# A change to a kernel

A Trainium2 kernel in raw Bass. Each change is traced through the code before it is run; then its result is given, and at the end why.

## The inputs

From the reference program:

~~~python
kernel_name = 'mk_decoder_postln_d1_seqx_r4_9ef18f'
~~~

The reference program's inputs, by name, type and shape:

~~~text
x: float32 [16, 128, 256]
ctx_1024: float32 [16, 128, 256]
L0_attn_wq_lin: float32 [256, 256]
L0_attn_bq_lin: float32 [256]
L0_attn_wk_lin: float32 [256, 256]
L0_attn_bk_lin: float32 [256]
L0_attn_wv_lin: float32 [256, 256]
L0_attn_bv_lin: float32 [256]
L0_attn_wq_loc: float32 [256, 256]
L0_attn_bq_loc: float32 [256]
L0_attn_wk_loc: float32 [256, 256]
L0_attn_bk_loc: float32 [256]
L0_attn_wv_loc: float32 [256, 256]
L0_attn_bv_loc: float32 [256]
L0_attn_wo: float32 [256, 256]
L0_attn_bo: float32 [256]
L0_attn_wg1: float32 [768, 256]
L0_attn_bg1: float32 [256]
L0_attn_wg2: float32 [256, 256]
L0_attn_bg2: float32 [256]
L0_attn_rel_bias: float32 [129, 16]
L0_attn_ln_g: float32 [256]
L0_attn_ln_b: float32 [256]
L0_xattn_Wq: float32 [256, 256]
L0_xattn_Wk: float32 [256, 256]
L0_xattn_Wv: float32 [256, 256]
L0_xattn_Wo: float32 [256, 256]
L0_ffn_router_weight: float32 [32, 256]
L0_ffn_router_bias: float32 [32]
L0_ffn_gate_w: float32 [32, 128, 256]
L0_ffn_up_w: float32 [32, 128, 256]
L0_ffn_down_w: float32 [32, 256, 128]
L0_ffn_shared_gate_w: float32 [256, 256]
L0_ffn_shared_up_w: float32 [256, 256]
L0_ffn_shared_down_w: float32 [256, 256]
~~~

## The kernel

This version passes the check below. Parts that the changes do not touch are left out, as marked.

~~~python
from contextlib import ExitStack
import concourse.bass as bass
import numpy as np
from concourse import mybir
F32 = mybir.dt.float32
F16 = mybir.dt.float16
ALU = mybir.AluOpType
ACT = mybir.ActivationFunctionType
AX_X = mybir.AxisListType.X
U32 = mybir.dt.uint32
P = 128
D = 256
KT = D // P
NB = 16
NH = 16
HD = D // NH
HALF = 32
NG = 4
GH = NH // NG
# ... lines 20 to 24 left out
EI = 128
# ... lines 26 to 40 left out
C_WG1, C_WG2, C_WO = 1536, 2304, 2560
W1COLS = 2816
C_XQ, C_XK, C_XV, C_XO = 0, 256, 512, 768
# ... lines 44 to 54 stand in the diff
    return [2 * g, 2 * g + 1, NH // 2 + 2 * g, NH // 2 + 2 * g + 1]
def wait(eng, sem, value):
    if not isinstance(value, int) or value > 0:
        eng.wait_ge(sem, value)
# ... lines 59 to 66 left out
    def wait(self, pe, use, n):
        i = n + self.lags[use]
        for order in self.orders:
            k = order.index(use) if use in order else 0
            while use in order and i + k // len(order) >= 0:
                k -= 1
                prev = order[k % len(order)]
                tile = i + k // len(order) - self.lags[prev]
                if 0 <= tile < NB:
                    pe.wait_ge(self.emptied[prev], self.reads.get(prev, 1) * (tile + 1))
                    break
def at(n):
    return bass.ds(n, 1)
def decoder_kernel(nc, x, ctx_t, wcat, vecs, rowvecs, rel_bias, consts, masks, experts, rbias_d, out):
    es = ExitStack()
    with es:
# ... lines 83 to 85 left out
        def sem(name):
            stage_sems.append(nc.alloc_semaphore(name=name))
            return stage_sems[-1]
        banks = [es.enter_context(nc.psum_tensor(f"bank{i}", [P, 512], F32)) for i in range(8)]
        xs = sb("xs", [P, NB, D])
        hT = sb("hT", [P, NB, 2, KT, P], F16)
        w2_hi = sb("w2_hi", [P, KT, W2COLS], F16)
        w2_lo = sb("w2_lo", [P, KT, W2COLS], F16)
        ident = sb("ident", [P, P])
        par = sb("par", [P, 2])
        vec = sb("vec", [P, NVEC])
# ... lines 97 to 103 stand in the diff
        w_lo_done, w_lo_late = sem("w_lo_done"), sem("w_lo_late")
        parq_ready, bo_ready = sem("parq_ready"), sem("bo_ready")
        setup = sem("setup")
        halfbg_ready = sem("halfbg_ready")
        pad_set, padded = sem("pad_set"), sem("padded")
        x_rows = nc.dram_tensor("x_rows", ((NE * BLOCKS + 1) * P, RW), U32, kind="Internal").ap()
        y_rows = nc.dram_tensor("y_rows", (NDEST, D), F32, kind="Internal").ap()
        x_tiles = x.rearrange("b p d -> p b d")
        w_tiles = wcat.rearrange("(k p) c -> p k c", p=P)
        lasting = len(stage_sems)
        with ExitStack() as st:
            def s1(name, shape, dt=F32):
                return sb(name, shape, dt, st)
            w_hi = s1("w_hi", [P, KT, W1COLS], F16)
            w_lo = s1("w_lo", [P, KT, W1COLS], F16)
            w_parts = ((w_hi, w2_hi), (w_lo, w2_lo))
            wst = s1("wst", [P, WB, KT, WCHUNK])
            rel = s1("rel", [P, NG, GH, P])
            rows = s1("rows", [P, 5 * D])
# ... lines 123 to 135 left out
            share, bo2 = s1("share", [P, P], F16), s1("bo2", [P, 2 * D], F16)
# ... lines 137 to 168 left out
            def wait_split(eng, c):
                if c >= NPROJ:
                    eng.wait_ge(w_lo_late, c - NPROJ + 1)
                else:
                    wait(eng, w_lo_done, c + 1)
            def pieces_at(i, table):
                return table.get(i, ())
            o_bank, shared_banks = banks[4], banks[0:4] + banks[5:8]
            LAGS = {"PJ3": 3, "P0": 4, "PJ4": 2, "P1": 4, "KV0": 4, "KV1": 4, "PJ1": 3, "TT": 5, "WO": 7, "S0": 3, "S1": 3, "S2": 3,
                    "S3": 3, "Z2": 6, "P2": 4, "PJ2": 2, "PJ5": 2, "T": 0, "P3": 4, "Z1": 5, "NUM": 4}
            ORDERS = [["PJ4", "S3"],
                      ["KV0", "WO", "Z2", "Z1"],
                      ["S2", "NUM"],
                      ["PJ1", "PJ2", "P3"],
                      ["P0", "S0", "PJ5"],
                      ["P1", "S1", "T"],
                      ["PJ3", "KV1", "TT", "P2"]]
# ... lines 186 to 189 left out
            wait_turn = Turns(ORDERS, LAGS, {"Z1": 2, "Z2": 2, "PJ1": 2, "PJ3": 2, "PJ4": 2, "PJ5": 2}, emptied).wait
            k_bank = room["PJ5"][:, 0:KT * P].rearrange("p (k t) -> p k t", k=KT)
# ... lines 192 to 207 left out
            mixa, mixb, mixhi_r, mixlo_r = sem("mixa"), sem("mixb"), sem("mixhi_r"), sem("mixlo_r")
            ln2_stat, ln2_mv, ln2_var, ln2_rstd = sem("ln2_stat"), sem("ln2_mv"), sem("ln2_var"), sem("ln2_rstd")
            x1_ready = sem("x1_ready")
# ... lines 211 to 232 stand in the diff
                    pool.memset(padrow[:, D:D + 1], PAD_DEST).then_inc(pad_set, 1)
                    pool.memset(padrow[:].bitcast(F32)[:, D + 1:D + 2], 0.0).then_inc(pad_set, 1)
                    pool.memset(neghalf[:], -0.5).then_inc(setup, 1)
                    pool.memset(share[:], 2.0 / P).then_inc(setup, 1)
                    pool.memset(vlin[:, :, D:D + 1], 1.0).then_inc(setup, 1)
# ... lines 238 to 245 stand in the diff
                        cs = slice(col, col + width)
                        pool.tensor_tensor(w_parts[1][t][:, :, cs], wst[:, c % WB, :, 0:width], w_parts[0][t][:, :, cs], ALU.subtract
                                           ).then_inc(w_lo_late, 1)
# ... lines 249 to 256 left out
                    def hTlo(n):
                        if live(n):
                            pool.wait_ge(hThi_ready, n + 1)
                            pool.tensor_tensor(hT[:, n, 1], hTf[:, n % 2], hT[:, n, 0], ALU.subtract).then_inc(hTlo_ready, 1)
# ... lines 261 to 268 left out
                    def ma(n):
                        if live(n):
# ... lines 271 to 273 left out
                            pool.tensor_tensor(gt[:, s], gt[:, s], ldif[:, s], ALU.mult).then_inc(mixa, 1)
# ... lines 275 to 288 left out
                    def ld(n):
                        if live(n):
# ... lines 291 to 293 left out
                            pool.tensor_tensor(ldif[:, s], lwTf[:, s, 0:2], lwTf[:, s, 2:4], ALU.subtract).then_inc(ldif_r, 1)
                    def lwlo(n):
                        if live(n):
# ... lines 297 to 299 left out
                            pool.tensor_tensor(lwT_lo[:, s], lwTf[:, s], lwT_hi[:, s], ALU.subtract).then_inc(lwlo_r, 1)
                    def mlo(n):
                        if live(n):
# ... lines 303 to 306 left out
                            pool.tensor_tensor(mix_lo[:, s], mix[:, s], mix_hi[:, s], ALU.subtract).then_inc(mixlo_r, 1)
                    def kqn(n):
                        if live(n):
                            s = n % 2
                            pool.wait_ge(emptied["PJ1"], 2 * n + 1)
                            pool.wait_ge(emptied["PJ3"], 2 * (n + 1))
                            wait(pool, kq_ex, n - 1)
                            pool.tensor_scalar(kq_neg[:, s], kq[:, s], 0.0, None, ALU.min).then_inc(kq_min, 1)
                    def z1lo(n):
                        if live(n):
# ... lines 317 to 319 left out
                            pool.tensor_tensor(z1_lo[:, s], z1f[:, s], z1_hi[:, s], ALU.subtract).then_inc(z1lo_r, 1)
                    def vlo(n):
                        if live(n):
# ... lines 323 to 325 left out
                            pool.tensor_tensor(vloc_lo[:, s, :, 0:HD], vloc[:, s].rearrange("p (h d) -> p h d", h=NH), vloc_hi[:, s, :, 0:HD],
                                               ALU.subtract).then_inc(vlo_r, 1)
                    def xn_(n):
                        if live(n):
# ... lines 330 to 332 left out
                            pool.tensor_scalar(xn[:, s], xs[:, n], mv[:, s, 0:1], rstd[:, s], ALU.subtract, ALU.mult).then_inc(xn_ready, 1)
                    def x1(n):
                        if live(n):
                            s = n % 2
                            pool.wait_ge(ln2_rstd, n + 1)
                            pool.tensor_scalar(xs[:, n], yt[:, s], mv2[:, s, 0:1], rstd2[:, s], ALU.subtract, ALU.mult).then_inc(x1_ready, 1)
# ... lines 339 to 345 left out
                    for i in range(NB + 8):
# ... lines 347 to 361 left out
                        for c in pieces_at(i, POOL_PIECES):
                            low_part(c)
                @block.scalar
                def _(act):
                    def high_part(c):
# ... lines 367 to 376 stand in the diff
                            wait(act, hTlo_ready, n - 1)
                            for k in range(KT):
# ... lines 379 to 386 left out
                    def vhi(n):
                        if live(n):
                            s = n % 2
                            act.wait_ge(emptied["PJ2"], n + 1)
# ... lines 391 to 398 left out
                    def qhi(n):
                        if live(n):
                            act.wait_ge(filled["PJ4"], n + 1)
                            wait(act, sc_ps[NG - 1], n - 1)
                            for k in range(KT):
                                act.activation(q_hi[:, n % 2, k], room["PJ4"][:, k * P:(k + 1) * P], ACT.Identity,
                                               bias=vec[:, V_BQLOC + k:V_BQLOC + k + 1]).then_inc(qhi_r, 1)
                    def kfh(n):
                        if live(n):
                            act.wait_ge(filled["PJ5"], n + 1)
                            wait(act, parq_ready, 1 - n)
# ... lines 410 to 418 left out
                    def exps(n, g):
                        if live(n):
                            act.wait_ge(sc_part[g], (GH - 1) * (n + 1))
                            act.wait_ge(sc_rd[g], n + 1)
                            for j in range(GH):
                                done = act.activation(sc[:, g, j], sc[:, g, j], ACT.Exp, bias=mn[:, n % 2, g, j:j + 1], scale=-1.0)
                            done.then_inc(sc_exp[g], 1)
# ... lines 426 to 452 left out
                            wait(act, filled["Z2"], n - 1)
                            act.activation(z1_hi[:, n % 2], z1f[:, n % 2], ACT.Copy).then_inc(z1hi_r, 1)
# ... lines 455 to 460 stand in the diff
                                act.activation(gt[:, n % 2, k], room["Z2"][:, k * P:(k + 1) * P], ACT.Tanh,
                                               bias=halfbg2[:, k:k + 1], scale=0.5).then_inc(emptied["Z2"], 1)
                    for i in range(NB + 6):
# ... lines 464 to 483 left out
                        for c in pieces_at(i, ACT_PIECES):
                            high_part(c)
                @block.vector
                def _(dve):
                    def low_part(c):
                        t, col, width = W_PIECES[c]
                        dve.wait_ge(w_hi_done, c + 1)
# ... lines 491 to 515 stand in the diff
                            wait(dve, xn_ready, n - 1)
                            dve.bn_aggr(mv[:, s], stats[:, s]).then_inc(ln_mv, 1)
# ... lines 518 to 533 stand in the diff
                        if live(n):
                            dve.wait_ge(filled["PJ3"], n + 1)
                            wait(dve, filled["NUM"], n - 1)
                            for k in range(KT):
                                dve.tensor_scalar(kq[:, n % 2, D + k * P:D + (k + 1) * P], room["PJ3"][:, k * P:(k + 1) * P],
                                                  vec[:, V_BQLIN + k:V_BQLIN + k + 1], None, ALU.add).then_inc(emptied["PJ3"], 1)
# ... lines 540 to 544 left out
                    def qlo(n):
                        if live(n):
# ... lines 547 to 549 left out
                            for k in range(KT):
                                dve.scalar_tensor_tensor(q_lo[:, s, k], room["PJ4"][:, k * P:(k + 1) * P], vec[:, V_BQLOC + k:V_BQLOC + k + 1],
                                                         q_hi[:, s, k], ALU.add, ALU.subtract).then_inc(emptied["PJ4"], 1)
                    def kfl(n):
                        if live(n):
# ... lines 555 to 557 left out
                            for b in range(2):
                                dve.scalar_tensor_tensor(k_lo[:, s, :, b], k_bank, parq[:, b:b + 1], k_hi[:, s, :, b], ALU.mult, ALU.subtract
                                                         ).then_inc(emptied["PJ5"], 1)
# ... lines 561 to 566 stand in the diff
                                dve.tensor_tensor_reduce(
                                    out=sc[:, g, j], in0=sc_bank[g][:, j * P:(j + 1) * P], in1=rel[:, g, j],
                                    scale=-1.0, scalar=-NEG, op0=ALU.add, op1=ALU.min, accum_out=mn[:, n % 2, g, j:j + 1]
                                ).then_inc(sc_rd[g] if j == GH - 1 else sc_part[g], 1)
                    def p_low(n, g):
                        if live(n):
                            dve.wait_ge(pThi_r[g], n + 1)
                            wait(dve, pv_ps, NG * n + g - 1)
                            dve.tensor_tensor(pT_lo[:, g % 2], pT_bank[g][:].rearrange("p (h k) -> p h k", h=GH), pT_hi[:, g % 2],
                                              ALU.subtract).then_inc(pT_rd[g], 1)
# ... lines 577 to 581 left out
                    def lw1(n):
                        if live(n):
# ... lines 584 to 586 left out
                            dve.tensor_tensor(lw[:, s, 1].rearrange("p (h d) -> p h d", h=NH), o_heads[:, :, 0:HD],
                                              rsum[:, s].unsqueeze(2).to_broadcast([P, NH, HD]), ALU.mult).then_inc(pv_rd, 1)
                    def lw0(n):
                        if live(n):
# ... lines 591 to 599 left out
                            dve.tensor_scalar(lw[:, s, 0], room["NUM"][:, 0:D], rden[:, s], None, ALU.mult).then_inc(emptied["NUM"], 1)
                    def yt_(n):
                        if live(n):
# ... lines 603 to 605 left out
                            dve.scalar_tensor_tensor(yt[:, s], xs[:, n], 4.0, room["WO"][:, 0:D], ALU.mult, ALU.add).then_inc(emptied["WO"], 1)
# ... lines 607 to 615 left out
                    for i in range(NB + 8):
# ... lines 617 to 631 left out
                        lw0(i - 5)
                        rs(i - 5)
                        p_low(i - 4, 0)
# ... lines 635 to 646 stand in the diff
                            pe.wait_ge(emptied["PJ4"], 2 * (n + 1))
                            pe.wait_ge(emptied["PJ5"], 2 * (n + 1))
                            for j in range(NG):
                                wait_turn(pe, f"S{j}", n)
                            for m in range(KT):
                                for t, (qq, kk) in enumerate(((q_hi, k_hi), (q_hi, k_lo), (q_lo, k_hi))):
                                    for j in range(NG):
                                        r = slice(32 * j, 32 * j + 32)
                                        done = pe.matmul(sc_bank[j][:, m * 2 * P:(m + 1) * 2 * P], qq[r, s, m],
                                                         kk[r, s, m].rearrange("p b t -> p (b t)"), start=t == 0, stop=t == 2)
                                        if m == KT - 1 and t == 2:
                                            done.then_inc(sc_ps[j], 1)
# ... lines 659 to 665 left out
                    def weighted(n, g):
                        if live(n):
# ... lines 668 to 672 left out
                            for j, h in enumerate(group_heads(g)):
                                for t, (pp, vv) in enumerate(((pT_hi, vloc_hi), (pT_hi, vloc_lo), (pT_lo, vloc_hi))):
                                    last = pe.matmul(o_bank[:, h * (HD + 1):(h + 1) * (HD + 1)], pp[:, g % 2, j], vv[:, s, h],
                                                     start=t == 0, stop=t == 2)
                            last.then_inc(pv_ps, 1)
# ... lines 678 to 683 stand in the diff
                                for k in range(KT):
                                    last = pe.matmul(room[u][:, 0:width], hT[:, n, hp, k], w[:, k, col:col + width], start=t == 0, stop=t == 5)
                                    t += 1
                            last.then_inc(filled[u], 1)
# ... lines 688 to 693 stand in the diff
                            for m in range(KT):
                                if bias:
                                    pe.matmul(room[u][:, m * P:(m + 1) * P], bo2[:, D + m * P:D + (m + 1) * P], share[:], start=True, stop=False)
                                t = 0
                                for w, hp in ((w_hi, 0), (w_lo, 0), (w_hi, 1)):
                                    for k in range(KT):
                                        last = pe.matmul(room[u][:, m * P:(m + 1) * P], w[:, k, col + m * P:col + (m + 1) * P], hT[:, n, hp, k],
# ... lines 701 to 710 left out
                    def kv(n):
                        if live(n):
                            s = n % 2
                            pe.wait_ge(kq_ready, n + 1)
                            pe.wait_ge(emptied["PJ1"], 2 * (n + 1))
# ... lines 716 to 738 left out
                    def gate1(n):
                        if live(n):
                            s = n % 2
                            wait_turn(pe, "Z1", n)
                            if n == 0:
                                pe.wait_ge(w_lo_late, N1 - NPROJ)
                            pe.wait_ge(lwlo_r, n + 1)
                            for m in range(KT):
                                t = 0
                                for w, hp in ((w_hi, 0), (w_lo, 0), (w_hi, 1)):
                                    for k in range(6):
                                        part = (lwT_hi, lwT_lo)[hp][:, s, k] if k < 4 else hT[:, n, hp, k - 4]
                                        col = C_WG1 + (k // 2) * D + m * P
                                        last = pe.matmul(room["Z1"][:, m * P:(m + 1) * P], w[:, k % 2, col:col + P], part, start=t == 0, stop=t == 17)
# ... lines 753 to 767 left out
                    def out_proj(n):
                        if live(n):
# ... lines 770 to 775 stand in the diff
                                for k in range(KT):
                                    last = pe.matmul(room["WO"][:, 0:D], m_[:, s, k], w[:, k, C_WO:C_WO + D], start=False, stop=t == 5)
                                    t += 1
                            last.then_inc(filled["WO"], 1)
                    for i in range(NB + 7):
                        weighted(i - 5, 2)
                        feature_major(i - 3, "PJ3", C_QLIN)
                        transposed(i - 4, 0)
                        feature_major(i - 2, "PJ4", C_QLOC)
# ... lines 785 to 787 left out
                        token_major(i - 3, "PJ1", C_KVLIN, 2 * D)
# ... lines 789 to 794 left out
                        token_major(i - 2, "PJ2", C_VLOC, D)
                        weighted(i - 4, 1)
                        feature_major(i - 2, "PJ5", C_KLOC, True)
# ... lines 798 to 805 left out
        c.sem, c.banks, c.x_rows, c.y_rows = sem, banks, x_rows, y_rows
        c.xs, c.xT, c.w_hi, c.w_lo = xs, hT, w2_hi, w2_lo
# ... lines 808 to 823 left out
def chain(eng, sem, per, n):
    done = [0]
    def link(instruction):
        done[0] += 1
        instruction.then_inc(sem, 1)
        eng.wait_ge(sem, per * n + done[0])
        assert done[0] <= per
# ... lines 831 to 833 left out
def cross_attention(nc, c, ctx_t, experts, consts, rbias_d, out):
    sem, banks, xs, w_hi, w_lo, ident, par, neghalf = c.sem, c.banks, c.xs, c.w_hi, c.w_lo, c.ident, c.par, c.neghalf
    ctx_tiles = ctx_t.rearrange("(k p) (b t) -> p k b t", p=P, t=P)
    shared = c
    with ExitStack() as st:
# ... lines 839 to 934 left out
        with nc.Block() as block:
            @block.sync
            def _(sp):
                sp.dma_start(shared.tri[:], consts[:, P:2 * P]).then_inc(rc_in, 16)
                sp.dma_start(shared.first[:], consts[:, 2 * P:2 * P + NE]).then_inc(rc_in, 16)
                sp.dma_start(dest_f[:].rearrange("p n k -> p (n k)"), consts[:, 2 * P + 2 * NE + 1:]).then_inc(rc_in, 16)
                sp.dma_start(shared.rbias[:], rbias_d.rearrange("(a n) -> a n", a=1).broadcast_to([P, NE])).then_inc(rc_in, 16)
                def context(n):
                    if live(n):
                        wait(sp, clo_r, n - 1)
                        sp.dma_start(cst[:, n % 2], ctx_tiles[:, :, n]).then_inc(ctx_in[n % 2], 16)
                def expert(n, k):
                    if live(n):
                        wait(sp, we_lo_done[k], n)
                        sp.dma_start(east[:, k], experts[:, n * 2 + k]).then_inc(we_in[k], 16)
                def spread_rows(n):
                    if live(n):
                        q = n % RR
                        sp.wait_ge(xhl_lo, n + 1)
                        wait(sp, shared.scattered[q], 16 * TOPK * (n // RR))
                        sp.dma_start(rows4[:, q, :, 0:D], xhl[:, n % 4].bitcast(U32).rearrange("p s d -> p (s d)").unsqueeze(1).to_broadcast([P, TOPK, D])
# ... lines 956 to 962 left out
            def _(pool):
# ... lines 964 to 966 left out
                def c_low(n):
                    if live(n):
# ... lines 969 to 971 left out
                        pool.tensor_tensor(c_lo[:, n % 2], cst[:, n % 2], c_hi[:, n % 2], ALU.subtract).then_inc(clo_r, 1)
                def x1_low(n):
                    if live(n):
                        pool.wait_ge(x1hi_r, n + 1)
                        pool.tensor_tensor(x1[:, n % 2, 1], xs[:, n], x1[:, n % 2, 0], ALU.subtract).then_inc(x1lo_r, 1)
                def we_low(n, k):
                    if live(n):
                        pool.wait_ge(we_hi_done[k], n + 1)
                        pool.tensor_tensor(shared.we_lo[:, n * 2 + k], east[:, k], shared.we_hi[:, n * 2 + k], ALU.subtract).then_inc(we_lo_done[k], 1)
                def ao_low(n):
                    if live(n):
                        pool.wait_ge(aohi_r, n + 1)
                        pool.tensor_tensor(aox[:, n % 2, 1], ao[:, n % 2], aox[:, n % 2, 0], ALU.subtract).then_inc(aolo_r, 1)
# ... lines 985 to 992 left out
                def xhl_low(n):
                    if live(n):
                        pool.wait_ge(xhl_hi, n + 1)
                        pool.tensor_tensor(xhl[:, n % 4, 1], xs[:, n], xhl[:, n % 4, 0], ALU.subtract).then_inc(xhl_lo, 1)
# ... lines 997 to 1018 left out
            def _(act):
# ... lines 1020 to 1026 left out
                def x1_high(n):
                    if live(n):
                        wait(act, filled["XT"], n - 1)
                        act.activation(x1[:, n % 2, 0], xs[:, n], ACT.Copy).then_inc(x1hi_r, 1)
# ... lines 1031 to 1055 left out
                def exps(n, g):
                    if live(n):
                        act.wait_ge(xmn_r[g], n + 1)
                        wait(act, xpT_ps[g], n)
                        for j in range(GH):
                            done = act.activation(scx[:, g, j], sc_bank[g][:, j * P:(j + 1) * P], ACT.Exp, bias=mnx[:, n % 2, g, j:j + 1],
                                                  scale=-1.0)
                        done.then_inc(xsc_exp[g], 1)
# ... lines 1064 to 1078 left out
                def xhl_high(n):
                    if live(n):
# ... lines 1081 to 1083 left out
                        act.activation(xhl[:, n % 4, 0], xs[:, n], ACT.Copy).then_inc(xhl_hi, 1)
# ... lines 1085 to 1116 left out
            def _(dve):
# ... lines 1118 to 1126 left out
                def p_low(n, g):
                    if live(n):
                        dve.wait_ge(xpThi_r[g], n + 1)
                        wait(dve, xpv_ps, NG * n + g - 1)
                        dve.tensor_tensor(pTx_lo[:, g % 2], pT_bank[g][:].rearrange("p (h k) -> p h k", h=GH), pTx_hi[:, g % 2],
                                          ALU.subtract).then_inc(xpT_rd[g], 1)
                def xk_low(n):
                    if live(n):
                        wait(dve, xsc_ps[NG - 1], n - 1)
                        dve.wait_ge(xkhi_r, 2 * (n + 1))
                        for b in range(2):
                            dve.scalar_tensor_tensor(xk_lo[:, n % 2, :, b], features("XPK"), par[:, b:b + 1], xk_hi[:, n % 2, :, b],
                                                     ALU.mult, ALU.subtract).then_inc(emptied["XPK"], 1)
                def xq_low(n):
                    if live(n):
                        dve.wait_ge(xqhi_r, n + 1)
                        dve.scalar_tensor_tensor(xq_lo[:, n % 2], features("XPQ"), -QK_SCALE, xq_hi[:, n % 2], ALU.mult, ALU.subtract
                                                 ).then_inc(emptied["XPQ"], 1)
                def xv_low(n):
                    if live(n):
                        dve.wait_ge(xvhi_r, n + 1)
                        dve.tensor_tensor(xv_lo[:, n % 2, :, 0:HD], of_heads("XPV"), xv_hi[:, n % 2, :, 0:HD], ALU.subtract).then_inc(emptied["XPV"], 1)
# ... lines 1149 to 1153 left out
                def ao_(n):
                    if live(n):
                        dve.wait_ge(xpv_rec, n + 1)
                        wait(dve, aolo_r, n - 1)
                        dve.tensor_tensor(ao[:, n % 2].rearrange("p (h d) -> p h d", h=NH), o_heads[:, :, 0:HD],
                                          rsx[:, n % 2].unsqueeze(2).to_broadcast([P, NH, HD]), ALU.mult).then_inc(xpv_rd, 1)
# ... lines 1160 to 1168 left out
                def x2(n):
                    if live(n):
                        s = n % 2
                        dve.wait_ge(xln_rstd, n + 1)
                        dve.tensor_scalar(xs[:, n], room["XWO"][:, 0:D], xmv[:, s, 0:1], xrstd[:, s], ALU.subtract, ALU.mult).then_inc(x2_ready, 1)
# ... lines 1174 to 1191 left out
                def picks(n):
                    if live(n):
# ... lines 1194 to 1198 left out
                        link(dve.tensor_tensor(cand[:, s, 0:NE].rearrange("p (g e) -> p g e", g=NGRP),
                                               sfc[:, s].rearrange("p (g e) -> p g e", g=NGRP),
                                               gmask[:, s].unsqueeze(2).to_broadcast([P, NGRP, EG]), ALU.mult))
# ... lines 1202 to 1210 left out
                def weights(n):
                    if live(n):
                        s = n % 2
                        link = chain(dve, weight_step, WEIGHT_STEPS, n)
                        link(dve.scalar_tensor_tensor(wraw[:, s], cout[:, s, 0:NE], TAKEN, score[:, s], ALU.is_equal, ALU.mult,
# ... lines 1216 to 1218 left out
                        link(dve.tensor_scalar(wt[:, s], wraw[:, s], winv[:, s], ROUTE_SCALE, ALU.mult, ALU.mult))
                def places(n):
                    if live(n):
# ... lines 1222 to 1226 left out
                        link(dve.tensor_tensor(ykey[:, s], slots[:, s], selc[:, s], ALU.mult))
# ... lines 1228 to 1269 left out
            def _(pe):
# ... lines 1271 to 1273 left out
                W = (w_hi, w_lo)
# ... lines 1275 to 1309 left out
                def scores(n, g):
                    if live(n):
# ... lines 1312 to 1316 left out
                        for m in range(KT):
                            for t, (qq, kk) in enumerate(((xq_hi, xk_hi), (xq_hi, xk_lo), (xq_lo, xk_hi))):
                                for j in (g, g + 1):
                                    r = slice(32 * j, 32 * j + 32)
                                    done = pe.matmul(sc_bank[j][:, m * 2 * P:(m + 1) * 2 * P], qq[r, s, m],
                                                     kk[r, s, m].rearrange("p b t -> p (b t)"), start=t == 0, stop=t == 2)
                                    if m == KT - 1 and t == 2:
                                        done.then_inc(xsc_ps[j], 1)
# ... lines 1325 to 1395 left out
def expert_layer(nc, c, consts, out):
    sem, banks, xs, W, ident, neghalf = c.sem, c.banks, c.xs, (c.w_hi, c.w_lo), c.ident, c.neghalf
    E = (c.we_hi, c.we_lo)
    CT = 2
    NCH = NB // CT
    CW = CT * P
    U = 4
    G = 16
# ... lines 1404 to 1407 left out
    with ExitStack() as st:
# ... lines 1409 to 1418 left out
        after = s3("after", [P, NE])
# ... lines 1420 to 1467 left out
        GT_BANK = [b[:].bitcast(F16)[:, 0:2 * D].rearrange("p (s k t) -> p s k t", s=2, k=KT) for b in banks[6:8]]
        GU_BANK, DN_BANK = banks[0:4], banks[4:6]
        def xg_word(dt, q, w):
            return xg[:, q, D + w:D + w + 1].bitcast(dt)
        with nc.Block() as block_:
            @block_.sync
            def _(sp):
                sp.dma_start(known[:], consts[:, 2 * P + NE:2 * P + 2 * NE + 1]).then_inc(k_in, 16)
                sp.wait_ge(fill_r, 1)
                for half_ in range(2):
                    _, rows = nc.values_load_multi_w_load_instructions(
                        fill_row[0:1, half_ * NE // 2:(half_ + 1) * NE // 2], engines=[mybir.EngineType.SP], min_val=0, max_val=NE * CAP - P,
                        skip_runtime_bounds_check_because="an expert's rows start at a multiple of CAP and are at most CAP - P")
                    for v in rows:
                        sp.dma_start(c.x_rows[bass.ds(v, P), :], c.padrow[:]).then_inc(filled, 16)
                for q in range(RR):
                    sp.wait_ge(c.scattered[q], 16 * TOPK * len(range(q, NB, RR)))
                sp.wait_ge(c.padded, 16)
                sp.wait_ge(filled, 16 * NE)
                sp.wait_ge(tab_ready, 2)
                for n in range(NT):
                    if n % G == 0:
                        _, rows = nc.values_load_multi_w_load_instructions(
                            tile_row[0:1, n:n + G], engines=[mybir.EngineType.SP], min_val=0, max_val=NE * CAP,
                            skip_runtime_bounds_check_because="the table's rows are at most NE * CAP")
                    if n >= G:
                        m = n - G
                        sp.wait_ge(stored[m % YO], 16 * (m // YO + 1))
                    sp.dma_start(xg[:, n % G], c.x_rows[bass.ds(rows[n % G], P), :]).then_inc(gathered[n % G], 16)
                for q in range(YO):
                    sp.wait_ge(stored[q], 16 * NT // YO)
# ... lines 1499 to 1556 left out
            def _(dve):
# ... lines 1558 to 1585 left out
                def shared_chunk(i, p, h):
# ... lines 1587 to 1597 left out
                    if live(n, NCH):
                        dve.wait_ge(sd_ps, n + 1)
                        some = slice(n * CT, n * CT + CT)
# ... lines 1601 to 1644 left out
            def _(pe):
                def products(o, lhs, rhs, tiles, width):
                    for m in range(tiles):
                        t = 0
                        for x_, y_ in ((0, 0), (0, 1), (1, 0)):
                            for k in range(KT):
                                done = pe.matmul(o[:, m * width:(m + 1) * width], lhs(x_, k, m), rhs(y_, k, m),
# ... lines 1652 to 1654 left out
                def shared_chunk(i, p, h):
# ... lines 1656 to 1662 left out
                    if live(n, NCH):
                        H = (sh_hi, sh_lo)
# ... lines 1665 to 1675 left out
                def tile(i, s, h):
# ... lines 1677 to 1689 left out
                    if live(n, NT):
                        pe.wait_ge(gathered[n % G], 16 * (n // G + 1))
                        wait(pe, gt_r, n - 1)
                        for part in range(2):
                            for k in range(KT):
                                done = pe.transpose(GT_BANK[n % 2][:, part, k], xg[:].bitcast(F16)[:, n % G, (part * KT + k) * P:(part * KT + k + 1) * P],
# ... lines 1696 to 1698 left out
                    if live(n, NT):
                        e = owners[n]
                        H = (eh_hi, eh_lo)
                        pe.wait_ge(ehlo_r, n + 1)
                        wait(pe, yo_r, n - 1)
                        for t, (x_, y_) in enumerate(((0, 0), (0, 1), (1, 0))):
                            done = pe.matmul(DN_BANK[n % 2][:, 0:D], H[x_][:, n % U], E[y_][:, at(e), 4 * EI:6 * EI].rearrange("p a w -> p (a w)"),
# ... lines 1706 to 1719 left out
def host_arrays(a):
    L, X, F = "L0_attn_", "L0_xattn_", "L0_ffn_"
# ... lines 1722 to 1728 left out
    rowvecs = np.concatenate([a[L + n] for n in ("bk_lin", "bv_lin", "bv_loc", "bo", "bk_loc")])
# ... lines 1730 to 1732 left out
    rel = np.stack([relpad[h][apart] for g in range(NG) for h in group_heads(g)], axis=1).reshape(P, NH * P)
# ... lines 1734 to 1746 left out
~~~

## The check

Each version is built for the chip and then run in the instruction-level simulator with its race detector on. The run must end, and the outputs must be finite and agree with the reference within bounds. A version can fail by a data race, a semaphore race, a deadlock, NaN or inf, wrong values, a read of memory that it has not written, or a refusal by the build. The simulator fills memory that was never written with NaN and refuses most reads of bytes that still belong to an earlier tile.

## Change 1, to the kernel above

~~~diff
--- before.py
+++ after.py
@@ -44,11 +44,13 @@
 C_SG, C_SU, C_SD = 1024, 1280, 1536
 C_RT, W2COLS = 1792, 1824
 WCHUNK = 256
-WB = 4
+WB = 6
 NPROJ = C_WG1 // WCHUNK
-ACT_PIECES = {**{k: (6 + k,) for k in range(5)}, **{k: (k + 1,) for k in range(10, 18)}}
-POOL_PIECES = {**{k: (5 + k,) for k in range(1, 6)}, **{k: (k - 2,) for k in range(13, 21)}}
-W_PIECES = [(0, c, WCHUNK) for c in range(0, W1COLS, WCHUNK)] + [(1, c, 228) for c in range(0, W2COLS, 228)]
+FIRST_PIECES = (4, 2, 5, 3, 0, 1)
+DVE_PIECES = {0: (0,), 1: (1, 2), 2: (3, 4, 5)}
+ACT_PIECES = {0: (2,), 1: (3, 4), 2: (5, 6), 3: (7, 8), 4: (9, 10), **{k: (k + 1,) for k in range(10, 18)}}
+POOL_PIECES = {3: (6,), 4: (7, 8), 5: (9, 10), **{k: (k - 2,) for k in range(13, 21)}}
+W_PIECES = [(0, c * WCHUNK, WCHUNK) for c in (*FIRST_PIECES, *range(NPROJ, W1COLS // WCHUNK))] + [(1, c, 228) for c in range(0, W2COLS, 228)]
 N1 = W1COLS // WCHUNK
 V_G, V_B, V_BQLIN, V_BQLOC, V_BKLOC, V_BG1, V_BG2, NVEC = 0, 2, 4, 6, 8, 10, 12, 14
 def group_heads(g):
@@ -97,7 +99,8 @@
         neghalf = sb("neghalf", [P, 1])
         padrow = sb("padrow", [P, RW], U32)
         x_in = [sem(f"x_in{c}") for c in range(4)]
-        const_in = sem("const_in")
+        x_first = sem("x_first")
+        const_in, rows_in = sem("const_in"), sem("rows_in")
         rel_in = sem("rel_in")
         w_in = [sem(f"w_in{c}") for c in range(WB)]
         w_hi_done = sem("w_hi_done")
@@ -211,22 +214,28 @@
             with nc.Block() as block:
                 @block.sync
                 def _(sp):
-                    sp.dma_start(xs[:, 0:4, :], x_tiles[:, 0:4, :]).then_inc(x_in[0], 16)
+                    def piece(c):
+                        t, col, width = W_PIECES[c]
+                        wait_split(sp, c - WB)
+                        sp.dma_start(wst[:, c % WB, :, 0:width], w_tiles[:, :, t * W1COLS + col:t * W1COLS + col + width]).then_inc(w_in[c % WB], 16)
+                    sp.dma_start(xs[:, 0], x_tiles[:, 0]).then_inc(x_first, 16)
                     sp.dma_start(ident[:], consts[:, 0:P]).then_inc(const_in, 16)
                     sp.dma_start(vec[:], vecs).then_inc(const_in, 16)
                     sp.dma_start(par[:], masks).then_inc(const_in, 16)
+                    sp.dma_start(xs[:, 1:4, :], x_tiles[:, 1:4, :]).then_inc(x_in[0], 16)
+                    for c in range(3, NPROJ):
+                        piece(c)
+                    sp.dma_start(xs[:, 4:8, :], x_tiles[:, 4:8, :]).then_inc(x_in[1], 16)
                     sp.dma_start(rows[:], rowvecs.rearrange("(a n) -> a n", a=1).broadcast_to([P, 5 * D])
-                                 ).then_inc(const_in, 16)
+                                 ).then_inc(rows_in, 16)
+                    sp.dma_start(rel[:].rearrange("p g h k -> p (g h k)"), rel_bias).then_inc(rel_in, 16)
+                    for c in range(NPROJ, len(W_PIECES)):
+                        piece(c)
+                        if c in (8, 10):
+                            k = {8: 2, 10: 3}[c]
+                            sp.dma_start(xs[:, 4 * k:4 * k + 4, :], x_tiles[:, 4 * k:4 * k + 4, :]).then_inc(x_in[k], 16)
                     sp.wait_ge(pad_set, 3)
                     sp.dma_start(x_rows[NE * CAP:NE * CAP + P, :], padrow[:]).then_inc(padded, 16)
-                    for c, (t, col, width) in enumerate(W_PIECES):
-                        wait_split(sp, c - WB)
-                        sp.dma_start(wst[:, c % WB, :, 0:width], w_tiles[:, :, t * W1COLS + col:t * W1COLS + col + width]).then_inc(w_in[c % WB], 16)
-                        if c == 3:
-                            sp.dma_start(rel[:].rearrange("p g h k -> p (g h k)"), rel_bias).then_inc(rel_in, 16)
-                        if c in (1, 2, 5):
-                            k = {1: 1, 2: 2, 5: 3}[c]
-                            sp.dma_start(xs[:, 4 * k:4 * k + 4, :], x_tiles[:, 4 * k:4 * k + 4, :]).then_inc(x_in[k], 16)
                 @block.gpsimd
                 def _(pool):
                     pool.memset(padrow[:, 0:D], 0).then_inc(pad_set, 1)
@@ -238,8 +247,6 @@
                     pool.memset(vloc_hi[:, :, :, HD:HD + 1], 1.0).then_inc(setup, 1)
                     pool.memset(vloc_lo[:, :, :, HD:HD + 1], 0.0).then_inc(setup, 1)
                     pool.wait_ge(setup, 5)
-                    pool.wait_ge(const_in, 64)
-                    pool.wait_ge(parq_ready, 1)
                     def low_part(c):
                         t, col, width = W_PIECES[c]
                         pool.wait_ge(w_hi_done, c + 1)
@@ -367,10 +374,12 @@
                         t, col, width = W_PIECES[c]
                         act.wait_ge(w_in[c % WB], 16 * (c // WB + 1))
                         act.activation(w_parts[0][t][:, :, col:col + width], wst[:, c % WB, :, 0:width], ACT.Copy).then_inc(w_hi_done, 1)
-                    for c in range(NPROJ):
+                    for c in range(3):
+                        t, col, width = W_PIECES[c]
+                        act.dma_start(wst[:, c % WB, :, 0:width], w_tiles[:, :, t * W1COLS + col:t * W1COLS + col + width]).then_inc(w_in[c % WB], 16)
+                    for c in range(2):
                         high_part(c)
-                    act.wait_ge(const_in, 64)
-                    act.wait_ge(halfbg_ready, 1)
+                    act.wait_ge(const_in, 48)
                     def hTf_(n):
                         if live(n):
                             act.wait_ge(filled["T"], n + 1)
@@ -455,6 +464,7 @@
                     def gt_(n):
                         if live(n):
                             act.wait_ge(filled["Z2"], n + 1)
+                            wait(act, halfbg_ready, 1 - n)
                             wait(act, mixb, n - 1)
                             wait(act, mixhi_r, n - 1)
                             for k in range(KT):
@@ -491,25 +501,24 @@
                         cs = slice(col, col + width)
                         dve.tensor_tensor(w_parts[1][t][:, :, cs], wst[:, c % WB, :, 0:width], w_parts[0][t][:, :, cs], ALU.subtract
                                           ).then_inc(w_lo_done, 1)
-                    for c in range(NPROJ):
-                        low_part(c)
-                    dve.wait_ge(const_in, 64)
+                    dve.wait_ge(const_in, 48)
                     dve.tensor_scalar(halfbg2[:], vec[:, V_BG2:V_BG2 + 2], 0.5, None, ALU.mult).then_inc(halfbg_ready, 1)
                     dve.tensor_scalar(parq[:], par[:], QK_SCALE, None, ALU.mult).then_inc(parq_ready, 1)
-                    for at, times in ((0, 2.0), (D, 1.0)):
-                        some = slice(at, at + D)
-                        dve.tensor_scalar(bo2[:, some], rows[:, 3 * D + at:4 * D + at], times, None, ALU.mult).then_inc(bo_ready, 1)
-                    dve.wait_ge(bo_ready, 2)
-                    for at, times in ((0, 2.0), (D, 1.0)):
-                        some = slice(at, at + D)
-                        dve.scalar_tensor_tensor(bo2[P // 2:, some], rows[P // 2:, 3 * D + at:4 * D + at], times, bo2[P // 2:, some],
-                                                 ALU.mult, ALU.subtract).then_inc(bo_ready, 1)
-                    dve.wait_ge(rel_in, 16)
+                    def bo_parts():
+                        dve.wait_ge(rows_in, 16)
+                        for at, times in ((0, 2.0), (D, 1.0)):
+                            some = slice(at, at + D)
+                            dve.tensor_scalar(bo2[:, some], rows[:, 3 * D + at:4 * D + at], times, None, ALU.mult).then_inc(bo_ready, 1)
+                        dve.wait_ge(bo_ready, 2)
+                        for at, times in ((0, 2.0), (D, 1.0)):
+                            some = slice(at, at + D)
+                            dve.scalar_tensor_tensor(bo2[P // 2:, some], rows[P // 2:, 3 * D + at:4 * D + at], times, bo2[P // 2:, some],
+                                                     ALU.mult, ALU.subtract).then_inc(bo_ready, 1)
                     def st1(n):
                         if live(n):
                             s = n % 2
-                            if n % 4 == 0:
-                                dve.wait_ge(x_in[n // 4], 16)
+                            if n < 2 or n % 4 == 0:
+                                dve.wait_ge(x_in[n // 4] if n else x_first, 16)
                             wait(dve, ln_mv, n - 1)
                             dve.bn_stats(stats[:, s], xs[:, n]).then_inc(ln_stat, 1)
                             dve.wait_ge(ln_stat, n + 1)
@@ -518,16 +527,19 @@
                     def kqa(n):
                         if live(n):
                             dve.wait_ge(filled["PJ1"], n + 1)
+                            wait(dve, rows_in, 16 * (1 - n))
                             wait(dve, filled["NUM"], n - 1)
                             dve.tensor_tensor(kq[:, n % 2, 0:D], room["PJ1"][:, 0:D], rows[:, 0:D], ALU.add).then_inc(emptied["PJ1"], 1)
                     def vlin_(n):
                         if live(n):
                             dve.wait_ge(filled["PJ1"], n + 1)
+                            wait(dve, rows_in, 16 * (1 - n))
                             wait(dve, filled["KV1"], n - 1)
                             dve.tensor_tensor(vlin[:, n % 2, 0:D], room["PJ1"][:, D:2 * D], rows[:, D:2 * D], ALU.add).then_inc(emptied["PJ1"], 1)
                     def vloc_(n):
                         if live(n):
                             dve.wait_ge(filled["PJ2"], n + 1)
+                            wait(dve, rows_in, 16 * (1 - n))
                             wait(dve, vlo_r, n - 1)
                             dve.tensor_tensor(vloc[:, n % 2], room["PJ2"][:, 0:D], rows[:, 2 * D:3 * D], ALU.add).then_inc(emptied["PJ2"], 1)
                     def kqb(n):
@@ -561,6 +573,7 @@
                     def maxes(n, g):
                         if live(n):
                             dve.wait_ge(sc_ps[g], n + 1)
+                            wait(dve, rel_in, 16 * (1 - n))
                             wait(dve, pT_ps[g], n)
                             wait(dve, sc_exp[g], n - 1)
                             for j in range(GH):
@@ -635,12 +648,15 @@
                         lw1(i - 5)
                         qlo(i - 2)
                         p_low(i - 4, 1)
+                        for c in pieces_at(i, DVE_PIECES):
+                            low_part(c)
+                        if i == 5:
+                            bo_parts()
                 @block.tensor
                 def _(pe):
-                    pe.wait_ge(const_in, 64)
-                    pe.wait_ge(w_lo_done, NPROJ)
+                    pe.wait_ge(const_in, 48)
                     pe.wait_ge(setup, 5)
-                    pe.wait_ge(bo_ready, 4)
+                    pieces_of = {"PJ4": 1, "PJ2": 2, "PJ5": 3, "PJ3": 4, "PJ1": 6}
                     def scores(n):
                         if live(n):
                             s = n % 2
@@ -678,6 +694,7 @@
                     def token_major(n, u, col, width):
                         if live(n):
                             wait_turn(pe, u, n)
+                            wait(pe, w_lo_done, pieces_of[u] * (1 - n))
                             pe.wait_ge(hTlo_ready, n + 1)
                             t = 0
                             for hp, w in ((0, w_hi), (0, w_lo), (1, w_hi)):
@@ -688,6 +705,7 @@
                     def feature_major(n, u, col, bias=False):
                         if live(n):
                             wait_turn(pe, u, n)
+                            wait(pe, w_lo_done, pieces_of[u] * (1 - n))
                             pe.wait_ge(hTlo_ready, n + 1)
                             if bias:
                                 wait(pe, bo_ready, 4 * (1 - n))
@@ -770,6 +788,7 @@
                             s = n % 2
                             wait_turn(pe, "WO", n)
                             pe.wait_ge(mixlo_r, n + 1)
+                            wait(pe, bo_ready, 4 * (1 - n))
                             pe.matmul(room["WO"][:, 0:D], share[:], bo2[:, 0:D], start=True, stop=False)
                             t = 0
                             for m_, w in ((mix_hi, w_hi), (mix_hi, w_lo), (mix_lo, w_hi)):
~~~

### Trace

1. Hunks in order.
 - Constants: `WB = 6` (wst gains two slots), `FIRST_PIECES`, `DVE_PIECES`, new `ACT_PIECES` and `POOL_PIECES`, reordered `W_PIECES`.
 - Semaphores: `x_first` and `rows_in` added; `const_in` now counts three DMAs.
 - Sync queue: xs tile 0 alone, constants, xs 1:4, pieces 3 to 5, xs 4:8, rows, rel, then pieces 6 to 18 with the remaining xs groups; the pad row goes last.
 - Pool: two start waits removed (`const_in`, `parq_ready`).
 - ACT: issues the DMAs of pieces 0 to 2, runs two `high_part`s up front, waits `const_in` 48; the `halfbg_ready` wait moves into `gt_`.
 - DVE: up-front `low_part` loop removed; `bo_parts()` made; `rel_in` wait removed; `st1` waits changed.
 - DVE consumers: `rows_in` waits in `kqa`, `vlin_`, `vloc_`; a `rel_in` wait in `maxes`.
 - DVE loop tail: `low_part` by `DVE_PIECES`; `bo_parts()` at `i == 5`.
 - PE: start waits on `w_lo_done` and `bo_ready` removed; `pieces_of` waits in `token_major` and `feature_major`; a `bo_ready` wait in `out_proj`.

2. Piece numbering. `NPROJ` is 1536 // 256 = 6, `N1` is 11, and 1824 / 228 gives 8 more, so 19 pieces, 0 to 18. ACT takes 0, 1 up front, 2 at i=0, 3 and 4 at i=1, 5 and 6 at i=2, 7 and 8 at i=3, 9 and 10 at i=4, 11 to 18 at i=10 to 17. DVE takes 0; 1, 2; 3, 4, 5 at i=0, 1, 2. Pool takes 6 at i=3, 7 and 8 at i=4, 9 and 10 at i=5, 11 to 18 at i=13 to 20. Every list ascends without a gap, so the counts `w_hi_done >= c + 1`, `w_lo_done` and `w_lo_late` name the right pieces. Loop bounds NB + 6 = 22 and NB + 8 = 24 cover them.

3. Are the wst slots reused safely, with two queues issuing into them? Piece 6 lands in slot 0 after `wait_split(sp, 0)`, which is `w_lo_done >= 1`. That follows DVE's subtract of piece 0, which follows ACT's copy, which waited for `w_in[0] >= 16`. Pieces 7 and 8 behave alike. Piece 12 waits `w_lo_late >= 1`, the Pool subtract of piece 6. No two DMAs in flight share one `w_in`, as the Trainium skill's DMA page demands when it says one semaphore per in-flight slot. Closed.

4. Do the new input waits cover the first reads? `st1(0)` waits `x_first`, `st1(1)` waits `x_in[0]`, which covers tiles 1 to 3, and tiles 4, 8, 12 wait `x_in[1..3]`. `const_in` has exactly three increments of 16 and every reader waits 48. `rows` is waited at n=0 in the three adders and in `bo_parts`; `rel` in `maxes(0, g)`. The only printed Pool reader among the constants would be behind `xn_ready`-type waits; some of its lines are left out.

5. Column mapping. Pieces 0 to 5 hold chunks 4, 2, 5, 3, 0, 1. `pieces_of` wants PJ4 after 1, PJ2 after 2, PJ5 after 3, PJ3 after 4, PJ1 after 6. PJ1 is 2 * D wide, so two chunks, 0 and 1, fits. The values of `C_QLOC` and its fellows stand in left-out lines, so this stays unproved but consistent.

6. Does the weight staging stall PE at i=2? PJ4(0), PJ2(0) and PJ5(0) are issued there and need `w_lo_done` 1, 2 and 3. DVE supplies 1 at the end of i=0 and 3 at the end of i=1. Piece 2's high half comes from ACT at the end of i=0. The weight waits themselves are met without PE reaching i=3.

7. Now `bo_ready`. The call is `feature_major(i - 2, "PJ5", C_KLOC, True)`, so at PE trip i=2, n=0 and bias is true. The unchanged lines `if bias:` / `wait(pe, bo_ready, 4 * (1 - n))` then ask for `bo_ready >= 4`. Who raises it? Only the `then_inc(bo_ready, 1)` instructions, two plus two, and all four now sit in `bo_parts()`. That is called by `if i == 5: bo_parts()` at the foot of DVE's loop. So PE's third trip waits for the end of DVE's sixth.

8. Can DVE reach the foot of i=5 while PE is held in i=2? DVE's trip i=4 contains `p_low(i - 4, 0)` with n=0, which does `dve.wait_ge(pThi_r[0], 1)` and reads `pT_bank[0]`. That high half is a copy of transposed probabilities, and the transpose is PE's `transposed(i - 4, 0)`, issued in PE's trip i=4, behind the held wait on the same queue. Further, `scores(0)` itself has `pe.wait_ge(emptied["PJ5"], 2 * (n + 1))`, and PJ5 cannot be emptied before it is filled. The lines that increment `pThi_r` are left out, yet the data they produce need the PE transpose.

9. Is there an even earlier block? `qlo(i - 2)` at DVE i=3 is n=1 and reads `room["PJ4"]` and `q_hi` of tile 1. `qhi(1)` on ACT has `act.wait_ge(filled["PJ4"], 2)`, whose increment is PE's PJ4(1) in trip i=3, also behind the hold. So DVE should stop at i=3 in `qlo(1)`, or sooner at a consumer of PJ5(0). Either way i=5 is never finished.

10. Could PE go round the wait? The skill's PSUM page states that TensorE matmuls start and complete in program order, and only LDWEIGHTS is pulled ahead; a sequencer wait of PE is not skipped. Before the change the four increments preceded DVE's loop, so this wait was already met. The added wait in `out_proj`, at lag 7, is consistent with i=5; the PJ5 bias use at lag 2 is not.

11. Remaining places. wst grows by 2 * 2 * 256 * 4 = 4096 bytes per partition; the total cannot be formed because many allocations are left out. `halfbg_ready` and `parq_ready` are raised before DVE's loop, so the waits on them are met. The pad row still waits `pad_set` 3.

12. Weighing. The cycle is: PE at PJ5(0) waits for `bo_ready` 4, which is raised by DVE after i=5, while DVE at i=3 or i=4 waits for PE products issued after PJ5(0). It depends on no timing, so it holds on every schedule. Nothing else found comes before it. The forecast is a run that never ends.

Verdict before the run: it deadlocks (chance of passing: 3 in 100).

### Result

The version deadlocked.

~~~text
DeadlockException: Deadlock detected!
simulate(): machine quiescent with 35 timeline(s) still parked — deadlock:
  core 0 I-129: parked on SemWait { wait: SyncWait { sync_type: semaphore, id: 166, ant_name: Some("ln_mv"), wait_mode: sem_ge_imm, wait_value: Some(4), wait_reg: None }, receive_overhead_ns: 8 }
  core 0 I-2310: parked on SemWait { wait: SyncWait { sync_type: semaphore, id: 114, ant_name: Some("w_hi_done"), wait_mode: sem_ge_imm, wait_value: Some(6), wait_reg: None }, receive_overhead_ns: 7 }
  core 0 I-3775: parked on SemWait { wait: SyncWait { sync_type: semaphore, id: 118, ant_name: Some("bo_ready"), wait_mode: sem_ge_imm, wait_value: Some(4), wait_reg: None }, receive_overhead_ns: 29 }
[cut]
~~~

## Trying a fix

Step 7 found it: I-3775 is PE's `bo_ready` 4. DVE stops earlier than step 9 says: I-2310, `w_hi_done` 6, is `low_part(5)` at the foot of i=2, ACT likely held by PJ5(0). The repair must run `bo_parts()` before that; i=1's foot does.

~~~diff
--- before.py
+++ after.py
@@ -651,5 +651,5 @@
                         for c in pieces_at(i, DVE_PIECES):
                             low_part(c)
-                        if i == 5:
+                        if i == 1:
                             bo_parts()
                 @block.tensor
~~~

DVE passed the foot of i=1 in the failed run while PE was held, so the four increments now come without PE's third trip. `rows_in` needs only a DMA that the sync queue issues before any piece that waits for a slot. No count or allocation changes. The remaining risk is a second fault hidden by the deadlock: the unprinted `C_QLOC` order, or a left-out reader that relied on a removed start wait. Chance of passing: 85 in 100.

The patched version passed the check.

The pass confirms that the four increments at the foot of i=1 come in time, and shows no second fault. In the failed run DVE issued the foot of i=1 before PE stood at `bo_ready`, not while it did: PJ5(0) first waits for `w_lo_done` 3, which `low_part(2)` raises there. The patched version was not run on a chip. The patch cures the fault. It gives up deferring both bias halves to i=5: DVE now waits for `rows_in` at the foot of i=1. Only `bo2[:, D:2 * D]` feeds PJ5; the half for `out_proj`, at lag 7, could stay later under its own semaphore.

## Why change 1 failed

The rule follows from the code's queues: each runs its waits in order, so no wait may need an increment that another queue issues only after work held behind that wait. Before the change all four `bo_ready` increments preceded DVE's loop, so no PE product stood in front of them. On a chip (not run) the same waits cannot be met, so the failing version would hang.

The trace in hindsight. Steps 7 and 8 decided it: the wait of PJ5(0) against increments issued only at the foot of DVE's trip i=5.

Step 9 is false in "DVE should stop at i=3 in `qlo(1)`, or sooner at a consumer of PJ5(0)": `low_part(5)` at the foot of DVE's i=2 reads no PJ5. Step 12 repeats it: "DVE at i=3 or i=4". Step 6 checked counts 1 to 3 only and missed that piece 5's high half hangs on ACT's i=2. What holds ACT in that trip stands in left-out lines; `kfh(0)`, which waits for `filled["PJ5"]` 1, would fit.

Step 4 speaks of a printed Pool reader of the constants, but no printed Pool instruction reads `ident`, `vec`, `par`, `rows` or `rel`.

Step 8's `pThi_r` source and step 5's column constants rested on left-out lines. The patched version keeps that piece order and `pieces_of`, and its pass bears out step 5.

To carry over. When one-time setup moves from before an engine's loop into a later trip, find the earliest trip on every other queue that waits for it, and check that the setting engine can reach its trip without work held behind that wait.
